# Moving the one-hot start-up duos to the front of the field order, with a plain duo order, an earlier first pair of sample batches and a new load split for the start-up tables

A Trainium2 kernel in raw Bass, reviewed for correctness before it was run.

## The reference

~~~python
import numpy as np
import jax
import jax.numpy as jnp
def _softmax(x, axis=-1):
    return jax.nn.softmax(x, axis=axis)
def _gelu(x):
    return jax.nn.gelu(x, approximate=True)
def _silu(x):
    return jax.nn.silu(x)
def _sigmoid(x):
    return jax.nn.sigmoid(x)
def _layernorm(x, axis=-1, eps=1e-05):
    m = jnp.mean(x, axis=axis, keepdims=True)
    v = jnp.var(x, axis=axis, keepdims=True)
    return (x - m) / jnp.sqrt(v + eps)
def _scatter_add(tgt, idx, src, axis=0):
    return tgt.at[idx].add(src)
def _segment_sum(src, seg, n):
    return jax.ops.segment_sum(src, seg, n)
kernel_name = 'mk_dlrm_tower_d1_rec_r8_851d7a'
def setup_inputs(seed: int=0):
    np.random.seed(seed)
    _w = jnp.asarray
    def _rec_inputs():
        import jax
        import jax.numpy as jnp
        _tk = jax.random.key(seed)
        dense_ctx = jax.random.normal(jax.random.fold_in(_tk, 190), (2048, 16), jnp.float32)
        ids = jnp.stack([jax.random.randint(jax.random.fold_in(_tk, 200 + f), (2048,), 0, v, jnp.int32) for f, v in enumerate([1000, 12500, 1250, 1250, 125000, 12500, 12500, 1000, 125000, 12500, 1000, 1000, 1000, 125000, 1000, 1250, 1250, 12500, 1000, 1250, 1000, 1000, 1250, 12500, 1250, 12500, 12500, 1000, 1250, 1000, 1000, 1000, 1000, 1000, 1000, 1000, 1000, 1000, 1000, 1000])], axis=1)
        tbl_0 = 0.05 * jax.random.normal(jax.random.fold_in(_tk, 500 + 0), (1000, 64), jnp.float32)
        tbl_1 = 0.05 * jax.random.normal(jax.random.fold_in(_tk, 500 + 1), (12500, 64), jnp.float32)
        tbl_2 = 0.05 * jax.random.normal(jax.random.fold_in(_tk, 500 + 2), (1250, 64), jnp.float32)
        tbl_3 = 0.05 * jax.random.normal(jax.random.fold_in(_tk, 500 + 3), (1250, 64), jnp.float32)
        tbl_4 = 0.05 * jax.random.normal(jax.random.fold_in(_tk, 500 + 4), (125000, 64), jnp.float32)
        tbl_5 = 0.05 * jax.random.normal(jax.random.fold_in(_tk, 500 + 5), (12500, 64), jnp.float32)
        tbl_6 = 0.05 * jax.random.normal(jax.random.fold_in(_tk, 500 + 6), (12500, 64), jnp.float32)
        tbl_7 = 0.05 * jax.random.normal(jax.random.fold_in(_tk, 500 + 7), (1000, 64), jnp.float32)
        tbl_8 = 0.05 * jax.random.normal(jax.random.fold_in(_tk, 500 + 8), (125000, 64), jnp.float32)
        tbl_9 = 0.05 * jax.random.normal(jax.random.fold_in(_tk, 500 + 9), (12500, 64), jnp.float32)
        tbl_10 = 0.05 * jax.random.normal(jax.random.fold_in(_tk, 500 + 10), (1000, 64), jnp.float32)
        tbl_11 = 0.05 * jax.random.normal(jax.random.fold_in(_tk, 500 + 11), (1000, 64), jnp.float32)
        tbl_12 = 0.05 * jax.random.normal(jax.random.fold_in(_tk, 500 + 12), (1000, 64), jnp.float32)
        tbl_13 = 0.05 * jax.random.normal(jax.random.fold_in(_tk, 500 + 13), (125000, 64), jnp.float32)
        tbl_14 = 0.05 * jax.random.normal(jax.random.fold_in(_tk, 500 + 14), (1000, 64), jnp.float32)
        tbl_15 = 0.05 * jax.random.normal(jax.random.fold_in(_tk, 500 + 15), (1250, 64), jnp.float32)
        tbl_16 = 0.05 * jax.random.normal(jax.random.fold_in(_tk, 500 + 16), (1250, 64), jnp.float32)
        tbl_17 = 0.05 * jax.random.normal(jax.random.fold_in(_tk, 500 + 17), (12500, 64), jnp.float32)
        tbl_18 = 0.05 * jax.random.normal(jax.random.fold_in(_tk, 500 + 18), (1000, 64), jnp.float32)
        tbl_19 = 0.05 * jax.random.normal(jax.random.fold_in(_tk, 500 + 19), (1250, 64), jnp.float32)
        tbl_20 = 0.05 * jax.random.normal(jax.random.fold_in(_tk, 500 + 20), (1000, 64), jnp.float32)
        tbl_21 = 0.05 * jax.random.normal(jax.random.fold_in(_tk, 500 + 21), (1000, 64), jnp.float32)
        tbl_22 = 0.05 * jax.random.normal(jax.random.fold_in(_tk, 500 + 22), (1250, 64), jnp.float32)
        tbl_23 = 0.05 * jax.random.normal(jax.random.fold_in(_tk, 500 + 23), (12500, 64), jnp.float32)
        tbl_24 = 0.05 * jax.random.normal(jax.random.fold_in(_tk, 500 + 24), (1250, 64), jnp.float32)
        tbl_25 = 0.05 * jax.random.normal(jax.random.fold_in(_tk, 500 + 25), (12500, 64), jnp.float32)
        tbl_26 = 0.05 * jax.random.normal(jax.random.fold_in(_tk, 500 + 26), (12500, 64), jnp.float32)
        tbl_27 = 0.05 * jax.random.normal(jax.random.fold_in(_tk, 500 + 27), (1000, 64), jnp.float32)
        tbl_28 = 0.05 * jax.random.normal(jax.random.fold_in(_tk, 500 + 28), (1250, 64), jnp.float32)
        tbl_29 = 0.05 * jax.random.normal(jax.random.fold_in(_tk, 500 + 29), (1000, 64), jnp.float32)
        tbl_30 = 0.05 * jax.random.normal(jax.random.fold_in(_tk, 500 + 30), (1000, 64), jnp.float32)
        tbl_31 = 0.05 * jax.random.normal(jax.random.fold_in(_tk, 500 + 31), (1000, 64), jnp.float32)
        tbl_32 = 0.05 * jax.random.normal(jax.random.fold_in(_tk, 500 + 32), (1000, 64), jnp.float32)
        tbl_33 = 0.05 * jax.random.normal(jax.random.fold_in(_tk, 500 + 33), (1000, 64), jnp.float32)
        tbl_34 = 0.05 * jax.random.normal(jax.random.fold_in(_tk, 500 + 34), (1000, 64), jnp.float32)
        tbl_35 = 0.05 * jax.random.normal(jax.random.fold_in(_tk, 500 + 35), (1000, 64), jnp.float32)
        tbl_36 = 0.05 * jax.random.normal(jax.random.fold_in(_tk, 500 + 36), (1000, 64), jnp.float32)
        tbl_37 = 0.05 * jax.random.normal(jax.random.fold_in(_tk, 500 + 37), (1000, 64), jnp.float32)
        tbl_38 = 0.05 * jax.random.normal(jax.random.fold_in(_tk, 500 + 38), (1000, 64), jnp.float32)
        tbl_39 = 0.05 * jax.random.normal(jax.random.fold_in(_tk, 500 + 39), (1000, 64), jnp.float32)
        _rk = jax.random.fold_in(_tk, 7)
        W_top1 = 0.0354441 * jax.random.normal(jax.random.fold_in(_tk, 801), (796, 512), jnp.float32)
        W_top2 = 0.0441942 * jax.random.normal(jax.random.fold_in(_tk, 802), (512, 256), jnp.float32)
        W_top3 = 0.0625 * jax.random.normal(jax.random.fold_in(_tk, 803), (256, 1), jnp.float32)
        b_top1 = jnp.zeros((512,), jnp.float32)
        b_top2 = jnp.zeros((256,), jnp.float32)
        return (dense_ctx, ids, tbl_0, tbl_1, tbl_2, tbl_3, tbl_4, tbl_5, tbl_6, tbl_7, tbl_8, tbl_9, tbl_10, tbl_11, tbl_12, tbl_13, tbl_14, tbl_15, tbl_16, tbl_17, tbl_18, tbl_19, tbl_20, tbl_21, tbl_22, tbl_23, tbl_24, tbl_25, tbl_26, tbl_27, tbl_28, tbl_29, tbl_30, tbl_31, tbl_32, tbl_33, tbl_34, tbl_35, tbl_36, tbl_37, tbl_38, tbl_39, W_top1, b_top1, W_top2, b_top2, W_top3)
    dense_ctx, ids, tbl_0, tbl_1, tbl_2, tbl_3, tbl_4, tbl_5, tbl_6, tbl_7, tbl_8, tbl_9, tbl_10, tbl_11, tbl_12, tbl_13, tbl_14, tbl_15, tbl_16, tbl_17, tbl_18, tbl_19, tbl_20, tbl_21, tbl_22, tbl_23, tbl_24, tbl_25, tbl_26, tbl_27, tbl_28, tbl_29, tbl_30, tbl_31, tbl_32, tbl_33, tbl_34, tbl_35, tbl_36, tbl_37, tbl_38, tbl_39, W_top1, b_top1, W_top2, b_top2, W_top3 = _rec_inputs()
    def _L0_rec_setup():
        import jax, jax.numpy as jnp
        import numpy as np
        B, N, E = (1024, 40, 64)
        P = N * (N - 1) // 2
        def _pair_indices(n):
            row, col = ([], [])
            for i in range(n - 1):
                for j in range(i + 1, n):
                    row.append(i)
                    col.append(j)
            return (np.asarray(row), np.asarray(col))
        key = jax.random.key(seed)
        k1, k2 = jax.random.split(key)
        inputs = jax.random.normal(k1, (B, N, E), dtype=jnp.float32)
        std = float(np.sqrt(2.0 / (E + E)))
        param = jax.random.normal(k2, (E, P, E), dtype=jnp.float32) * std
        return {'inputs': inputs, 'param': param}
    _L0_rec_all = _L0_rec_setup()
    _L0_rec_in = {k: v for k, v in _L0_rec_all.items() if k in ('param',)}
    del _L0_rec_all
    return {'dense_ctx': dense_ctx, 'ids': ids, 'tbl_0': tbl_0, 'tbl_1': tbl_1, 'tbl_2': tbl_2, 'tbl_3': tbl_3, 'tbl_4': tbl_4, 'tbl_5': tbl_5, 'tbl_6': tbl_6, 'tbl_7': tbl_7, 'tbl_8': tbl_8, 'tbl_9': tbl_9, 'tbl_10': tbl_10, 'tbl_11': tbl_11, 'tbl_12': tbl_12, 'tbl_13': tbl_13, 'tbl_14': tbl_14, 'tbl_15': tbl_15, 'tbl_16': tbl_16, 'tbl_17': tbl_17, 'tbl_18': tbl_18, 'tbl_19': tbl_19, 'tbl_20': tbl_20, 'tbl_21': tbl_21, 'tbl_22': tbl_22, 'tbl_23': tbl_23, 'tbl_24': tbl_24, 'tbl_25': tbl_25, 'tbl_26': tbl_26, 'tbl_27': tbl_27, 'tbl_28': tbl_28, 'tbl_29': tbl_29, 'tbl_30': tbl_30, 'tbl_31': tbl_31, 'tbl_32': tbl_32, 'tbl_33': tbl_33, 'tbl_34': tbl_34, 'tbl_35': tbl_35, 'tbl_36': tbl_36, 'tbl_37': tbl_37, 'tbl_38': tbl_38, 'tbl_39': tbl_39, 'W_top1': W_top1, 'b_top1': b_top1, 'W_top2': W_top2, 'b_top2': b_top2, 'W_top3': W_top3, 'L0_rec_param': _L0_rec_in['param']}
def reference(dense_ctx, ids, tbl_0, tbl_1, tbl_2, tbl_3, tbl_4, tbl_5, tbl_6, tbl_7, tbl_8, tbl_9, tbl_10, tbl_11, tbl_12, tbl_13, tbl_14, tbl_15, tbl_16, tbl_17, tbl_18, tbl_19, tbl_20, tbl_21, tbl_22, tbl_23, tbl_24, tbl_25, tbl_26, tbl_27, tbl_28, tbl_29, tbl_30, tbl_31, tbl_32, tbl_33, tbl_34, tbl_35, tbl_36, tbl_37, tbl_38, tbl_39, W_top1, b_top1, W_top2, b_top2, W_top3, L0_rec_param):
    import jax
    import jax.numpy as jnp
    def _L0_rec_ref(inputs, param):
        import jax, jax.numpy as jnp
        import numpy as np
        B, N, E = (1024, 40, 64)
        P = N * (N - 1) // 2
        def _pair_indices(n):
            row, col = ([], [])
            for i in range(n - 1):
                for j in range(i + 1, n):
                    row.append(i)
                    col.append(j)
            return (np.asarray(row), np.asarray(col))
        n = inputs.shape[1]
        rowidx, colidx = _pair_indices(n)
        p = inputs[:, rowidx]
        q = inputs[:, colidx]
        out = jnp.einsum('bie,fie,bif->bi', p, param, q)
        return out[:, None, :]
    e = jnp.stack([tbl_0[ids[:, 0]], tbl_1[ids[:, 1]], tbl_2[ids[:, 2]], tbl_3[ids[:, 3]], tbl_4[ids[:, 4]], tbl_5[ids[:, 5]], tbl_6[ids[:, 6]], tbl_7[ids[:, 7]], tbl_8[ids[:, 8]], tbl_9[ids[:, 9]], tbl_10[ids[:, 10]], tbl_11[ids[:, 11]], tbl_12[ids[:, 12]], tbl_13[ids[:, 13]], tbl_14[ids[:, 14]], tbl_15[ids[:, 15]], tbl_16[ids[:, 16]], tbl_17[ids[:, 17]], tbl_18[ids[:, 18]], tbl_19[ids[:, 19]], tbl_20[ids[:, 20]], tbl_21[ids[:, 21]], tbl_22[ids[:, 22]], tbl_23[ids[:, 23]], tbl_24[ids[:, 24]], tbl_25[ids[:, 25]], tbl_26[ids[:, 26]], tbl_27[ids[:, 27]], tbl_28[ids[:, 28]], tbl_29[ids[:, 29]], tbl_30[ids[:, 30]], tbl_31[ids[:, 31]], tbl_32[ids[:, 32]], tbl_33[ids[:, 33]], tbl_34[ids[:, 34]], tbl_35[ids[:, 35]], tbl_36[ids[:, 36]], tbl_37[ids[:, 37]], tbl_38[ids[:, 38]], tbl_39[ids[:, 39]]], axis=1)
    z = _L0_rec_ref(e, L0_rec_param)
    z = z.reshape(z.shape[0], -1)
    h = jnp.concatenate([z, dense_ctx], axis=1)
    h = jnp.maximum(h @ W_top1 + b_top1, 0.0)
    h = jnp.maximum(h @ W_top2 + b_top2, 0.0)
    y = h @ W_top3
    return y
_drawn_inputs = setup_inputs
def setup_inputs(seed=0):
    import zlib
    import numpy as np
    out = dict(_drawn_inputs(seed))
    spreads = {'b_top1': (0.0, 0.1), 'b_top2': (0.0, 0.1)}
    factors = {}
    for name, (base, spread) in spreads.items():
        noise = np.random.default_rng([zlib.crc32(name.encode()), seed]).standard_normal(out[name].shape)
        drawn = base * np.exp(spread * noise) if base else spread * noise
        out[name] = jnp.asarray(drawn.astype(out[name].dtype))
    for name, factor in factors.items():
        out[name] = (out[name] * factor).astype(out[name].dtype)
    return out
~~~

## The kernel before

This version passed the check below.

~~~python
from contextlib import ExitStack
from itertools import product
import concourse.bass as bass
import numpy as np
from concourse import mybir
F32 = mybir.dt.float32
I32 = mybir.dt.int32
ALU = mybir.AluOpType
ACT = mybir.ActivationFunctionType
AX = mybir.AxisListType
P = 128
FIELDS = 40
E = 64
B = 2048
CH = 512
NCH = B // CH
BT = CH // P
DENSE = 16
H1, H2 = 512, 256
DUOS = FIELDS // 2
FIELD_AT = list(range(8)) + list(range(34, 40)) + list(range(8, 34))
HOT = [4, 5, 6]
VOCAB = 1000
PIECES = 8
PIECE = VOCAB // PIECES
RANKED = HOT + [0, 1, 7, 2, 3] + list(range(8, DUOS))
RANK = {d: n for n, d in enumerate(RANKED)}
ROWS = 8
ROW_DUOS = [[0, 1, 2, 3], [4, 5, 6, 7]]
KEPT = ROW_DUOS[0] + ROW_DUOS[1]
HALVES = len(ROW_DUOS)
SIDE = ROWS // 2
SECOND = 14
BATCH = 4
def rank(duos):
    return max(RANK[d] for d in duos)
SAMPLES = [(_m, 0) for _m in range(SIDE, DUOS)] + [(_m, 1) for _m in range(SECOND, DUOS)]
SAMPLES.sort(key=lambda x: (rank([x[0]] + ROW_DUOS[x[1]]), x))
FIELD_UNITS = []
for _m in range(DUOS):
    _done = [d for x, h in SAMPLES if x == _m for d in ROW_DUOS[h]]
    FIELD_UNITS += [("full", _m, _k) for _k in range(_m) if _k not in _done]
    if _m % 2:
        FIELD_UNITS.append(("diag", _m - 1, _m))
FIELD_UNITS.sort(key=lambda x: rank(x[1:]))
NF = len(FIELD_UNITS) // BATCH
NS = len(SAMPLES)
DVE_SUMS = [1, 4, 7, 9, 12, 15, 18, 20]
ACT_SUMS = [i for i in range(NS) if i not in DVE_SUMS]
BATCHES = []
for _j in range(NF):
    BATCHES.append(("fields", _j))
    while _j and sum(1 for x, _ in BATCHES if x == "samples") * (NF - 2) < NS * _j - NS:
        BATCHES.append(("samples", sum(1 for x, _ in BATCHES if x == "samples")))
NB = len(BATCHES)
NU = BATCH * NB
AT = {x: n for n, x in enumerate(BATCHES)}
assert NU == 200 and NF * BATCH == len(FIELD_UNITS)
QUADS = BATCH // 2
SLOTS = 16
GROUP_BATCHES = SLOTS // QUADS
FGROUPS = -(-NF // GROUP_BATCHES)
SGROUPS = -(-NS * 2 * ROWS // P)
PER_GROUP = P // (2 * ROWS)
GROUPS = [("fields", 0), ("samples", 0), ("fields", 1), ("samples", 1), ("fields", 2), ("samples", 2), ("fields", 3)]
NG = len(GROUPS)
GROUP_NO = {x: n for n, x in enumerate(GROUPS)}
assert NG == FGROUPS + SGROUPS
DENSE_ROW = 2 * (NF * QUADS - (FGROUPS - 1) * SLOTS)
assert DENSE_ROW + DENSE <= 32
SUM_PLACES = 2
RING = 3
PROD = 6
DPROD = 5
APROD = 6
SLACK = 1
LAYER_BATCHES = (9, 14, 19, 24, 29, 35, 41)
RAW = 4
STAGE = 4
ZS = 9
TURN = 10
LEAD = 12
FIRST_LEAD = 4
FIRST = {}
LAST = {}
for _b, (_kind, _x) in enumerate(BATCHES):
    for _i in range(BATCH):
        _u = BATCH * _b + _i
        if _kind == "fields":
            _used = FIELD_UNITS[BATCH * _x + _i][1:]
            for _d in _used:
                LAST[_d] = _u
        else:
            _m, _h = SAMPLES[_x]
            _used = [_m] + ROW_DUOS[_h]
            LAST[_m] = _u
        for _d in RANKED[: rank(_used) + 1]:
            FIRST.setdefault(_d, _u)
SUM_AT = {}
for _c in range(NCH):
    for _b, (_kind, _x) in enumerate(BATCHES):
        if _kind == "fields" and (_c, _x) != (NCH - 1, NF - 1):
            _next = BATCHES[(_b + 1) % NB][0]
            SUM_AT[NU * _c + BATCH * _b + (6 if _next == "samples" else 5)] = (_c, _x)
def apart(at):
    return not any(at - 4 <= x <= at for x in SUM_AT)
AUX_AT = {}
DUO_AT = {}
_at = -TURN
_early = min(FIRST[_d] - TURN * RANK[_d] for _d in RANKED)
for _c in range(NCH):
    for _d in RANKED:
        _at = max(_at + TURN - 1, NU * _c + TURN * RANK[_d] + _early - (LEAD if _c else FIRST_LEAD))
        _at = max(0, min(_at, NU * _c + FIRST[_d]))
        DUO_AT[_c, _d] = _at
        if _at < NU * _c + FIRST[_d] - 4:
            DUO_AT[_c, _d] = next((_at + u for u in (0, 1, -1, 2, -2, 3) if apart(_at + u)), _at)
        AUX_AT.setdefault(DUO_AT[_c, _d], []).append(("duo", _c, _d))
def clear(at):
    return not any(at - 5 < x < at + 4 for x in AUX_AT)
def place(at, use):
    AUX_AT.setdefault(next((u for u in range(at, at + 12) if clear(u)), at), []).append(use)
for _n, _d in enumerate(HOT):
    place(NU // 8 + 20 * _n, ("back", 0, _d))
LAYERS = [("h1", 0), ("h1", 1), ("h1", 2), ("h1", 3), ("h2", 0), ("h2", 1), ("y", 0)]
for _c in range(NCH - 1):
    for _b, (_x, _n) in zip(LAYER_BATCHES, LAYERS):
        place(NU * (_c + 1) + BATCH * _b, (_x, _c, _n))
REDUCE_AT = {}
ROOM = {"h1": 5, "h2": 3}
_waiting = []
for _n in range(NCH * NU):
    _c, _u = divmod(_n, NU)
    _kind, _x = BATCHES[_u // BATCH]
    if _kind == "samples" and _x in DVE_SUMS:
        _waiting.append((_c, _x, _u % BATCH))
    _room = (_n in SUM_AT) + sum(ROOM.get(x[0], 0) for x in AUX_AT.get(_n + 1, ()))
    if _n == NCH * NU - 1 or len(_waiting) == DPROD:
        _room = max(_room, len(_waiting) if _n == NCH * NU - 1 else 1)
    for _ in range(min(_room, len(_waiting))):
        REDUCE_AT.setdefault(_n, []).append(_waiting.pop(0))
ACT_AT = {}
_at = 0
for _c in range(NCH):
    for _i in ACT_SUMS:
        for _t in range(BATCH):
            _at = max(_at + 3, 4 * (NB * _c + AT["samples", _i] + 1) + 2 * _t + SLACK)
            ACT_AT.setdefault(_at // 4, []).append((_c, _i, _t))
_last = {}
for _n, _sums in ACT_AT.items():
    for _c, _i, _t in _sums:
        _last[_c, _i // PER_GROUP] = max(_last.get((_c, _i // PER_GROUP), 0), BATCH * _n + 6)
for _n, _sums in REDUCE_AT.items():
    for _c, _i, _t in _sums:
        _last[_c, _i // PER_GROUP] = max(_last.get((_c, _i // PER_GROUP), 0), _n + 4)
for _c, _g in sorted(_last):
    if (_c, _g) != (NCH - 1, SGROUPS - 1):
        place(_last[_c, _g], ("turn", _c, _g))
AUX = [x for at in sorted(AUX_AT) for x in AUX_AT[at]]
AUX_NO = {x: n for n, x in enumerate(AUX)}
PLACE = {}
FREED = {}
_until = []
for _c in range(NCH):
    for _d in [d for d in RANKED if d % 2 == 0]:
        _free = [n for n, last in enumerate(_until) if last + RING + 1 < DUO_AT[_c, _d]]
        _n = _free[0] if _free else len(_until)
        FREED[_c, _d] = _until[_n] if _free else None
        _until[_n : _n + 1] = [NU * _c + max(LAST[_d], LAST[_d + 1])]
        PLACE[_c, _d], PLACE[_c, _d + 1] = 2 * _n, 2 * _n + 1
PLACES = 2 * len(_until)
GATHERS = [(_c, _d) for _c in range(NCH) for _d in RANKED if _c or _d not in HOT]
STAGED = [x for x in GATHERS if x[1] not in KEPT]
def pair_index(r, c):
    return r * (2 * FIELDS - 1 - r) // 2 + c - r - 1
def fm_mlp_kernel(nc, dense_t, ids_t, hot_ids, tables, param_b, W1g, b1t, W2t, b2t, W3t, out):
    out_v = out.rearrange("(a n) o -> a (n o)", n=CH)
    with ExitStack() as ctx:
        def sb(name, shape, dt=F32):
            return ctx.enter_context(nc.sbuf_tensor(name, shape, dt))
        def sem(name):
            return ctx.enter_context(nc.semaphore(name))
        ident = sb("ident", [P, P])
        sel = sb("sel", [P, 62])
        idx = sb("idx", [P, NCH, FIELDS, BT], I32)
        kept = sb("kept", [P, 2, HALVES, BT, SIDE * P])
        stage = sb("stage", [P, STAGE, BT, P])
        emb = sb("emb", [P, PLACES, CH])
        raw = sb("raw", [P, RAW, BATCH * P])
        prod = sb("prod", [P, PROD, 2, CH])
        act_prod = sb("act_prod", [P, APROD, 2, CH])
        dve_prod = sb("dve_prod", [P, DPROD, 2, CH])
        sums = sb("sums", [P, BT, SUM_PLACES * P])
        z = sb("z", [P, ZS, CH])
        W1 = sb("W1", [P, NG, H1])
        W2 = sb("W2", [P, H1 // P, H2])
        W3 = sb("W3", [P, H2 // P])
        b1 = sb("b1", [P, H1 // P])
        b2 = sb("b2", [P, H2 // P])
        h1 = sb("h1", [P, H1 // P, CH])
        h2 = sb("h2", [P, H2 // P, CH])
        y_out = h1[0:1, 0, :]
        codes = sb("codes", [P, PIECES])
        ring = ctx.enter_context(nc.psum_tensor("ring", [P, RING, 2, CH], F32))
        z_ps = ctx.enter_context(nc.psum_tensor("z_ps", [P, CH], F32))
        aux = ctx.enter_context(nc.psum_tensor("aux", [P, CH], F32))
        first_idx_loaded = sem("first_idx_loaded")
        idx_loaded = sem("idx_loaded")
        hot_loaded = [sem(f"hot_loaded{i}") for i in range(len(HOT))]
        codes_made = sem("codes_made")
        hot_made = sem("hot_made")
        hot_used = sem("hot_used")
        consts_loaded = sem("consts_loaded")
        consts_made = sem("consts_made")
        ident_zero = sem("ident_zero")
        sel_zero = sem("sel_zero")
        sums_zero = sem("sums_zero")
        pool_waited = sem("pool_waited")
        kept_gathered = [[sem(f"kept_gathered{i}_{j}") for j in range(len(KEPT))] for i in range(2)]
        stage_gathered = [sem(f"stage_gathered{i}") for i in range(STAGE)]
        raw_loaded = [sem(f"raw_loaded{i}") for i in range(RAW)]
        unit_ready = sem("unit_ready")
        prod_done = sem("prod_done")
        act_reduced = sem("act_reduced")
        dve_reduced = sem("dve_reduced")
        group_summed = sem("group_summed")
        z_saved = sem("z_saved")
        dense_loaded = sem("dense_loaded")
        aux_ready = sem("aux_ready")
        aux_saved = sem("aux_saved")
        tail_ready = sem("tail_ready")
        tail_saved = sem("tail_saved")
        stored = sem("stored")
        def staged(c, d):
            if d in KEPT:
                half, at = divmod(KEPT.index(d), SIDE)
                return kept[:, c % 2, half, :, P * at : P * at + P], kept_gathered[c % 2][KEPT.index(d)], (
                    c // 2 - (d in HOT and c % 2 == 0)
                )
            n = STAGED.index((c, d))
            return stage[:, n % STAGE, :, :], stage_gathered[n % STAGE], n // STAGE
        def hot_table(j, side):
            at = j * 2 * 2 * CH + side * PIECES * E
            return act_prod.rearrange("p a b n -> p (a b n)")[0:PIECE, at : at + PIECES * E]
        def hot_id(j, side):
            at = (j * 2 + 1) * 2 * CH + side * CH
            return act_prod.bitcast(I32).rearrange("p a b n -> p (a b n)")[0:PIECE, at : at + CH]
        def one_hot(side, k):
            return (kept[0:PIECE, 1, k // BT, k % BT, :], z[0:PIECE, k, :])[side]
        def z_place(c, kind, g):
            return (NG * c + GROUP_NO[kind, g]) % ZS
        def z_tenant(c, kind, g):
            return (NG * c + GROUP_NO[kind, g] - ZS) // NG
        def sampled(c, i, t):
            by = DVE_SUMS if i in DVE_SUMS else ACT_SUMS
            return BT * (len(by) * c + by.index(i)) + t
        def group_end(c, by, g):
            return BT * (len(by) * c + sum(1 for i in by if i < PER_GROUP * (g + 1)))
        def sums_place(c, g):
            return P * ((SGROUPS * c + g) % SUM_PLACES)
        def sums_of(c, i):
            at = sums_place(c, i // PER_GROUP) + 2 * ROWS * (i % PER_GROUP)
            return slice(at, at + 2 * ROWS)
        def sums_tenant(c, i):
            return divmod(SGROUPS * c + i // PER_GROUP - SUM_PLACES, SGROUPS)
        def h1_bank(m):
            return ring[:, (NCH * NU - RING + m // 2) % RING, m % 2, :]
        def h2_bank(m):
            return ring[:, (NCH * NU - 1) % RING, m, :]
        block = ctx.enter_context(nc.Block())
        @block.sync
        def _(sp):
            def load_weights(n):
                if n >= RAW:
                    sp.wait_ge(unit_ready, BATCH * (n - RAW + 1))
                sp.dma_start(raw[:, n % RAW, :], param_b[n % NB]).then_inc(raw_loaded[n % RAW], 16)
            def load_dense(c):
                sp.wait_ge(z_saved, FGROUPS * (c + 1))
                sp.dma_start(
                    z[DENSE_ROW : DENSE_ROW + DENSE, z_place(c, "fields", FGROUPS - 1), :],
                    dense_t[:, CH * c : CH * c + CH],
                ).then_inc(dense_loaded, 16)
            sp.dma_start(idx[:, 0, :, :], ids_t[:, 0, :, :]).then_inc(first_idx_loaded, 16)
            for j, d in enumerate(HOT):
                for side in range(2):
                    sp.dma_start(hot_id(j, side), hot_ids[:, 2 * j + side, :]).then_inc(hot_loaded[j], 16)
                    sp.dma_start(
                        hot_table(j, side), tables[2 * d + side].rearrange("(p k) e -> p (k e)", k=PIECES)
                    ).then_inc(hot_loaded[j], 16)
            for n in range(RAW):
                load_weights(n)
            sp.dma_start(idx[:, 1:, :, :], ids_t[:, 1:, :, :]).then_inc(idx_loaded, 16)
            for n in range(RAW, 3 * RAW):
                load_weights(n)
            sp.dma_start(b1[:], b1t).then_inc(consts_loaded, 16)
            sp.dma_start(b2[:], b2t).then_inc(consts_loaded, 16)
            sp.dma_start(W3[:], W3t).then_inc(consts_loaded, 16)
            sp.dma_start(W1[:], W1g).then_inc(consts_loaded, 16)
            sp.dma_start(W2[:], W2t).then_inc(consts_loaded, 16)
            for n in range(3 * RAW, NCH * NB):
                load_weights(n)
                if n >= NB and n % NB == RAW + 1:
                    load_dense(n // NB - 1)
            load_dense(NCH - 1)
        @block.gpsimd
        def _(pool):
            pool.memset(ident[:], 0.0).then_inc(ident_zero, 1)
            pool.wait_ge(ident_zero, 1)
            pool.affine_select(
                out=ident[:], in_=ident[:], compare_op=ALU.not_equal, fill=1.0, base=0, pattern=[[-1, P]],
                channel_multiplier=1,
            ).then_inc(consts_made, 1)
            pool.iota(
                codes[:], pattern=[[1, PIECES]], base=0, channel_multiplier=PIECES, allow_small_or_imprecise_dtypes=True
            ).then_inc(codes_made, 1)
            pool.wait_ge(first_idx_loaded, 16)
            pool.sem_inc(pool_waited, 1)
            for n, (c, d) in enumerate(GATHERS):
                to, landed, times = staged(c, d)
                if n == DUOS - len(HOT):
                    pool.wait_ge(idx_loaded, 16)
                    pool.wait_ge(aux_ready, AUX_NO["duo", 0, HOT[-1]] + 1)
                if d in KEPT:
                    if c >= 2:
                        pool.wait_ge(prod_done, NU * (c - 2) + BATCH * (AT["samples", NS - 1] + 1))
                elif STAGED.index((c, d)) >= STAGE:
                    tenant = STAGED[STAGED.index((c, d)) - STAGE]
                    pool.wait_ge(aux_ready, AUX_NO["duo", tenant[0], tenant[1]] + 1)
                for i, (f, t) in enumerate(product((2 * d, 2 * d + 1), range(BT))):
                    if n and i == 0:
                        _, landed_last, times_last = staged(*GATHERS[n - 1])
                        pool.wait_ge(landed_last, 16 * 2 * BT * (times_last + 1))
                        pool.sem_inc(pool_waited, 1)
                    pool.indirect_dma_start(
                        to[:, t, E * (f % 2) : E * (f % 2) + E], None, tables[f],
                        bass.IndirectOffsetOnAxis(ap=idx[:, c, f, t : t + 1], axis=0),
                    ).then_inc(landed, 16)
        @block.scalar
        def _(act):
            def save_aux(kind, c, n):
                act.wait_ge(aux_ready, AUX_NO[kind, c, n] + 1)
                if kind == "duo":
                    if n % 2 == 0 and FREED[c, n] is not None:
                        act.wait_ge(prod_done, FREED[c, n] + 1)
                    act.activation(emb[:, PLACE[c, n], :], aux[:], ACT.Copy).then_inc(aux_saved, 1)
                elif kind == "back":
                    act.activation(staged(c, n)[0], aux.rearrange("p (t n) -> p t n", n=P), ACT.Copy).then_inc(aux_saved, 1)
                elif kind == "turn":
                    if z_tenant(c, "samples", n) >= 0:
                        act.wait_ge(aux_ready, AUX_NO["h1", z_tenant(c, "samples", n), H1 // P - 1] + 1)
                    act.activation(z[:, z_place(c, "samples", n), :], aux[:], ACT.Copy).then_inc(aux_saved, 1)
                elif kind == "h1":
                    if (c, n) == (0, 0):
                        act.wait_ge(consts_loaded, 16 * 5)
                    elif n == 0:
                        act.wait_ge(stored, 16 * c)
                    act.activation(h1[:, n, :], aux[:], ACT.Relu, bias=b1[:, n : n + 1]).then_inc(aux_saved, 1)
                elif kind == "h2":
                    act.activation(h2[:, n, :], aux[:], ACT.Relu, bias=b2[:, n : n + 1]).then_inc(aux_saved, 1)
                else:
                    act.activation(y_out, aux[0:1, :], ACT.Copy).then_inc(aux_saved, 1)
                    act.wait_ge(aux_saved, AUX_NO[kind, c, n] + 1)
                    act.dma_start(out_v[c : c + 1, :], y_out).then_inc(stored, 16)
            def save_z(c, g):
                act.wait_ge(group_summed, FGROUPS * c + g + 1)
                if z_tenant(c, "fields", g) >= 0:
                    act.wait_ge(aux_ready, AUX_NO["h1", z_tenant(c, "fields", g), H1 // P - 1] + 1)
                act.activation(z[:, z_place(c, "fields", g), :], z_ps[:], ACT.Copy).then_inc(z_saved, 1)
            def reduce(c, i, t):
                tenant = sums_tenant(c, i)
                if tenant[0] < 0:
                    act.wait_ge(sums_zero, 1)
                else:
                    act.wait_ge(aux_ready, AUX_NO["turn", tenant[0], tenant[1]] + 1)
                act.wait_ge(prod_done, NU * c + BATCH * AT["samples", i] + t + 1)
                for j in range(2 * ROWS):
                    at = E * (j % ROWS)
                    part = act_prod[:, sampled(c, i, t) % APROD, j // ROWS, at : at + E]
                    at = sums_of(c, i).start + j
                    op = act.activation(part, part, ACT.Copy, accum_out=sums[:, t, at : at + 1])
                op.then_inc(act_reduced, 1)
            for n in range(NCH * NB):
                for x in ACT_AT.get(n, ()):
                    reduce(*x)
                for u in range(BATCH * n, BATCH * n + BATCH):
                    for kind, c, i in AUX_AT.get(u, ()):
                        save_aux(kind, c, i)
                    if u in SUM_AT:
                        c, j = SUM_AT[u]
                        if j % GROUP_BATCHES == GROUP_BATCHES - 1 or j == NF - 1:
                            save_z(c, j // GROUP_BATCHES)
            last = NCH - 1
            for n in range(NCH * NB, max(ACT_AT) + 1):
                for x in ACT_AT.get(n, ()):
                    reduce(*x)
            save_z(last, FGROUPS - 1)
            act.wait_ge(tail_ready, 1)
            act.wait_ge(stored, 16 * last)
            act.activation(z[:, z_place(last, "samples", SGROUPS - 1), :], aux[:], ACT.Copy).then_inc(tail_saved, 1)
            for m in range(H1 // P):
                act.wait_ge(tail_ready, 1 + m + 1)
                act.activation(h1[:, m, :], h1_bank(m), ACT.Relu, bias=b1[:, m : m + 1]).then_inc(
                    tail_saved, 1
                )
            for m in range(H2 // P):
                act.wait_ge(tail_ready, 1 + H1 // P + m + 1)
                act.activation(h2[:, m, :], h2_bank(m), ACT.Relu, bias=b2[:, m : m + 1]).then_inc(tail_saved, 1)
            act.wait_ge(tail_ready, 1 + H1 // P + H2 // P + 1)
            act.activation(y_out, aux[0:1, :], ACT.Copy).then_inc(tail_saved, 1)
            act.wait_ge(tail_saved, 1 + H1 // P + H2 // P + 1)
            act.dma_start(out_v[last : last + 1, :], y_out).then_inc(stored, 16)
            act.wait_ge(stored, 16 * NCH)
        @block.vector
        def _(dve):
            def reduce(c, i, t):
                tenant = sums_tenant(c, i)
                if tenant[0] < 0:
                    dve.wait_ge(sums_zero, 1)
                else:
                    dve.wait_ge(aux_ready, AUX_NO["turn", tenant[0], tenant[1]] + 1)
                dve.wait_ge(prod_done, NU * c + BATCH * AT["samples", i] + t + 1)
                made = dve_prod[:, sampled(c, i, t) % DPROD, :, :].rearrange("p a (j e) -> p (a j) e", e=E)
                dve.tensor_reduce(sums[:, t, sums_of(c, i)], made, AX.X, ALU.add).then_inc(dve_reduced, 1)
            dve.memset(sums[:], 0.0).then_inc(sums_zero, 1)
            dve.memset(sel[:], 0.0).then_inc(sel_zero, 1)
            dve.wait_ge(sel_zero, 1)
            dve.memset(sel[0:E, 30:31], 1.0).then_inc(consts_made, 1)
            dve.memset(sel[E:P, 31:32], 1.0).then_inc(consts_made, 1)
            dve.wait_ge(codes_made, 1)
            for j in range(len(HOT)):
                dve.wait_ge(hot_loaded[j], 16 * 4)
                for k, side in product(range(PIECES), range(2)):
                    i = 2 * k + side
                    if j and i == 2 * PIECES - 1:
                        dve.wait_ge(aux_ready, AUX_NO["duo", 0, HOT[j - 1]] + 1)
                    elif j:
                        dve.wait_ge(hot_used, (2 * PIECES - 1) * (j - 1) + i + 1)
                    dve.tensor_scalar(
                        one_hot(side, k), hot_id(j, side), codes[0:PIECE, k : k + 1], None, ALU.is_equal
                    ).then_inc(hot_made, 1)
            for n in range(NCH * NU):
                c, u = divmod(n, NU)
                kind, x = BATCHES[u // BATCH]
                t = u % BATCH
                dve.wait_ge(unit_ready, n + 1)
                if kind == "fields":
                    shape, m, k = FIELD_UNITS[BATCH * x + t]
                    if shape == "full":
                        by = emb[:, PLACE[c, k] : PLACE[c, k] + 1, :].to_broadcast([P, 2, CH])
                    else:
                        by = emb[:, PLACE[c, m] : PLACE[c, m] + 2, :]
                    to = prod[:, (BATCH * (NF * c + x) + t) % PROD, :, :]
                else:
                    by = kept[:, c % 2, SAMPLES[x][1], t : t + 1, :].to_broadcast([P, 2, CH])
                    if c == 0 and SAMPLES[x][1] == 1:
                        dve.wait_ge(aux_saved, AUX_NO["back", 0, HOT[-1]] + 1)
                    made = sampled(c, x, t)
                    if x in ACT_SUMS:
                        if made >= APROD:
                            dve.wait_ge(act_reduced, made - APROD + 1)
                        to = act_prod[:, made % APROD, :, :]
                    else:
                        if made >= DPROD:
                            dve.wait_ge(dve_reduced, made - DPROD + 1)
                        to = dve_prod[:, made % DPROD, :, :]
                dve.tensor_tensor(to, ring[:, n % RING, :, :], by, ALU.mult).then_inc(prod_done, 1)
                for x in REDUCE_AT.get(n, ()):
                    reduce(*x)
        @block.tensor
        def _(pe):
            pe.wait_ge(consts_made, 3)
            def layer1(to, c, m, groups):
                for g in groups:
                    mm = pe.matmul(
                        to, W1[:, g, P * m : P * m + P], z[:, (NG * c + g) % ZS, :], start=(g == 0), stop=(g == NG - 1)
                    )
                return mm
            def layer2(to, m, groups):
                for g in groups:
                    mm = pe.matmul(
                        to, W2[:, g, P * m : P * m + P], h1[:, g, :], start=(g == 0), stop=(g == H1 // P - 1)
                    )
                return mm
            def layer3(to, groups):
                for g in groups:
                    mm = pe.matmul(to, W3[:, g : g + 1], h2[:, g, :], start=(g == 0), stop=(g == H2 // P - 1))
                return mm
            def turn_sums(c, g):
                pe.wait_ge(act_reduced, group_end(c, ACT_SUMS, g))
                pe.wait_ge(dve_reduced, group_end(c, DVE_SUMS, g))
                for t in range(BT):
                    mm = pe.transpose(aux[:, P * t : P * t + P], sums[:, t, sums_place(c, g) : sums_place(c, g) + P], ident[:])
                return mm
            def spare_bank(kind, c, n):
                no = AUX_NO[kind, c, n]
                if no:
                    pe.wait_ge(aux_saved, no)
                if kind == "duo" and c == 0 and n in HOT:
                    j = HOT.index(n)
                    pe.wait_ge(hot_loaded[j], 16 * 4)
                    for k, side in product(range(PIECES), range(2)):
                        pe.wait_ge(hot_made, 2 * (PIECES * j + k) + side + 1)
                        mm = pe.matmul(
                            aux[E * side : E * side + E, :], hot_table(j, side)[:, E * k : E * k + E],
                            one_hot(side, k), start=(k == 0), stop=(k == PIECES - 1),
                        )
                        if (k, side) != (PIECES - 1, 1):
                            mm.then_inc(hot_used, 1)
                elif kind == "duo":
                    source, landed, times = staged(c, n)
                    pe.wait_ge(landed, 16 * 2 * BT * (times + 1))
                    for t in range(BT):
                        mm = pe.transpose(aux[:, P * t : P * t + P], source[:, t, :], ident[:])
                elif kind == "back":
                    for t in range(BT):
                        mm = pe.transpose(
                            aux[:, P * t : P * t + P], emb[:, PLACE[c, n], P * t : P * t + P], ident[:]
                        )
                elif kind == "turn":
                    mm = turn_sums(c, n)
                elif kind == "h1":
                    if n == 0:
                        pe.wait_ge(consts_loaded, 16 * 5)
                        pe.wait_ge(dense_loaded, 16 * (c + 1))
                    mm = layer1(aux[:], c, n, range(NG))
                elif kind == "h2":
                    mm = layer2(aux[:], n, range(H1 // P))
                else:
                    mm = layer3(aux[0:1, :], range(H2 // P))
                mm.then_inc(aux_ready, 1)
            def make_unit(n):
                c, u = divmod(n, NU)
                kind, x = BATCHES[u // BATCH]
                t = u % BATCH
                at = n // BATCH
                if t == 0:
                    pe.wait_ge(raw_loaded[at % RAW], 16 * (at // RAW + 1))
                newest = max([RANK[d] for d in RANKED if FIRST[d] == u], default=-1)
                if newest >= 0:
                    pe.wait_ge(aux_saved, AUX_NO["duo", c, RANKED[newest]] + 1)
                if n >= RING:
                    pe.wait_ge(prod_done, n - RING + 1)
                if kind == "fields":
                    shape, m, k = FIELD_UNITS[BATCH * x + t]
                    odd = m if shape == "full" else k
                    w = raw[:, at % RAW, P * t : P * t + P]
                    pe.matmul(ring[:, n % RING, 0, :], w[0:E], emb[0:E, PLACE[c, m], :], start=True, stop=True)
                    pe.matmul(
                        ring[:, n % RING, 1, :], w[E:P], emb[E:P, PLACE[c, odd], :], start=True, stop=True
                    ).then_inc(unit_ready, 1)
                else:
                    columns = emb[:, PLACE[c, SAMPLES[x][0]], P * t : P * t + P]
                    pe.matmul(ring[:, n % RING, 0, :], columns[0:E], raw[0:E, at % RAW, :], start=True, stop=True)
                    pe.matmul(
                        ring[:, n % RING, 1, :], columns[E:P], raw[E:P, at % RAW, :], start=True, stop=True
                    ).then_inc(unit_ready, 1)
            def sum_batch(c, j):
                pe.wait_ge(prod_done, NU * c + BATCH * (AT["fields", j] + 1))
                g = j // GROUP_BATCHES
                if j % GROUP_BATCHES == 0 and c + g:
                    pe.wait_ge(z_saved, FGROUPS * c + g)
                for i in range(QUADS):
                    slot = (QUADS * j + i) % SLOTS
                    for q in range(4):
                        mm = pe.matmul(
                            z_ps[32 * q : 32 * q + 32, :], sel[:, 30 - 2 * slot : 62 - 2 * slot],
                            prod[:, (BATCH * (NF * c + j) + 2 * i + q // 2) % PROD, q % 2, :],
                            start=(slot == 0), stop=(slot == SLOTS - 1 or (j == NF - 1 and i == QUADS - 1)),
                        )
                if j % GROUP_BATCHES == GROUP_BATCHES - 1 or j == NF - 1:
                    mm.then_inc(group_summed, 1)
            for n in range(NCH * NU):
                for kind, c, i in AUX_AT.get(n, ()):
                    spare_bank(kind, c, i)
                make_unit(n)
                if n in SUM_AT:
                    sum_batch(*SUM_AT[n])
            last = NCH - 1
            pe.wait_ge(z_saved, FGROUPS * NCH - 1)
            pe.wait_ge(aux_saved, len(AUX))
            for m in range(H1 // P - 1):
                if m == 0:
                    pe.wait_ge(prod_done, NCH * NU - 2)
                elif m == 1:
                    sum_batch(last, NF - 1)
                layer1(h1_bank(m), last, m, range(NG - 2))
            turn_sums(last, SGROUPS - 1).then_inc(tail_ready, 1)
            m = H1 // P - 1
            layer1(h1_bank(m), last, m, range(NG - 2))
            pe.wait_ge(tail_saved, 1)
            pe.wait_ge(dense_loaded, 16 * NCH)
            for m in range(H1 // P):
                layer1(h1_bank(m), last, m, range(NG - 2, NG)).then_inc(tail_ready, 1)
            for m in range(H2 // P):
                if m == 0:
                    for g in range(H1 // P):
                        pe.wait_ge(tail_saved, 1 + g + 1)
                        mm = layer2(h2_bank(m), m, [g])
                else:
                    mm = layer2(h2_bank(m), m, range(H1 // P))
                mm.then_inc(tail_ready, 1)
            for g in range(H2 // P):
                pe.wait_ge(tail_saved, 1 + H1 // P + g + 1)
                mm = layer3(aux[0:1, :], [g])
            mm.then_inc(tail_ready, 1)
def kernel(**inputs):
    import concourse.bacc as bacc
    from concourse.bass_utils import run_bass_kernel_spmd
    nc = bacc.Bacc("TRN2", target_bir_lowering=False, num_devices=1)
    W = {k: np.asarray(v) for k, v in inputs.items()}
    param = W["L0_rec_param"]
    param_b = np.zeros((NB, 2, E, BATCH, 2, E), param.dtype)
    W1g = np.zeros((P, NG, H1), W["W_top1"].dtype)
    def pair(r, c):
        a, b = FIELD_AT[r], FIELD_AT[c]
        return pair_index(min(a, b), max(a, b))
    def of_pair(r, c):
        w = param[:, pair(r, c)]
        return w if FIELD_AT[r] < FIELD_AT[c] else w.T
    for b, (kind, x) in enumerate(BATCHES):
        for i, side in product(range(BATCH), range(2)):
            if kind == "samples":
                for h in range(2):
                    m, half = SAMPLES[x]
                    r, c = 2 * ROW_DUOS[half][i] + h, 2 * m + side
                    param_b[b, side, :, i, h] = of_pair(r, c)
                    g, row = divmod(2 * ROWS * x + ROWS * side + 2 * i + h, P)
                    W1g[row, GROUP_NO["samples", g]] = W["W_top1"][pair(r, c)]
                continue
            shape, m, k = FIELD_UNITS[BATCH * x + i]
            q, j = divmod(2 * (BATCH * x + i) + side, 4)
            g, slot = divmod(q, SLOTS)
            for h in range(2):
                row = 32 * j + 2 * slot + h
                if shape == "full":
                    r, c = 2 * k + h, 2 * m + side
                    param_b[b, side, :, i, h] = of_pair(r, c)
                elif side == 0 and h == 1:
                    r, c = 2 * m, 2 * m + 1
                    param_b[b, side, :, i, h] = of_pair(r, c).T
                elif side == 1 and h == 0:
                    r, c = 2 * k, 2 * k + 1
                    param_b[b, side, :, i, h] = of_pair(r, c)
                else:
                    continue
                W1g[row, GROUP_NO["fields", g]] = W["W_top1"][pair(r, c)]
    W1g[DENSE_ROW : DENSE_ROW + DENSE, NG - 1] = W["W_top1"][-DENSE:]
    ids = W["ids"][:, FIELD_AT]
    hot_fields = [2 * d + side for d in HOT for side in range(2)]
    arrays = {
        "dense_t": np.ascontiguousarray(W["dense_ctx"].T),
        "ids_t": np.ascontiguousarray(ids.reshape(NCH, BT, P, FIELDS).transpose(2, 0, 3, 1)),
        "hot_ids": np.ascontiguousarray(np.broadcast_to(ids[:CH, hot_fields].T, (PIECE, len(hot_fields), CH))),
        "param_b": param_b.reshape(NB, P, BATCH * P),
        "W1g": W1g,
        "b1t": np.ascontiguousarray(W["b_top1"].reshape(H1 // P, P).T),
        "W2t": np.ascontiguousarray(W["W_top2"].reshape(H1 // P, P, H2).transpose(1, 0, 2)),
        "b2t": np.ascontiguousarray(W["b_top2"].reshape(H2 // P, P).T),
        "W3t": np.ascontiguousarray(W["W_top3"].reshape(H2 // P, P).T),
    }
    for f in range(FIELDS):
        arrays[f"tbl_{f}"] = np.ascontiguousarray(W[f"tbl_{f}"])
    ap = {
        name: nc.dram_tensor(name, a.shape, mybir.dt.from_np(a.dtype), kind="ExternalInput").ap()
        for name, a in arrays.items()
    }
    out = nc.dram_tensor("out", (B, 1), F32, kind="ExternalOutput").ap()
    tables = [ap[f"tbl_{f}"] for f in FIELD_AT]
    fm_mlp_kernel(
        nc, ap["dense_t"], ap["ids_t"], ap["hot_ids"], tables, ap["param_b"], ap["W1g"], ap["b1t"], ap["W2t"],
        ap["b2t"], ap["W3t"], out,
    )
    r = run_bass_kernel_spmd(nc, [arrays], core_ids=[0])
    return r.results[0]["out"]
~~~

## The change

The change puts six 1000-row fields, 34 to 39, at positions 0 to 5, so the duos built by one-hot matmul are simply duos 0, 1 and 2. The separate ranking of duos is no longer needed, and units, gathers and places follow duo order. Two sample batches now run straight after the second field batch, with the transposes back into `kept` issued at units 3, 5 and 6 to feed them. The start-up ids load on all 128 partitions, and each table loads as 112 plus 13 partitions, so that these DMAs spread over more engines.

~~~diff
--- before.py
+++ after.py
@@ -17,42 +17,42 @@
 BT = CH // P
 DENSE = 16
 H1, H2 = 512, 256
 DUOS = FIELDS // 2
-FIELD_AT = list(range(8)) + list(range(34, 40)) + list(range(8, 34))
-HOT = [4, 5, 6]
+FIELD_AT = list(range(34, 40)) + list(range(34))
+HOT = [0, 1, 2]
 VOCAB = 1000
 PIECES = 8
 PIECE = VOCAB // PIECES
-RANKED = HOT + [0, 1, 7, 2, 3] + list(range(8, DUOS))
-RANK = {d: n for n, d in enumerate(RANKED)}
+MOST = PIECE // 16 * 16
 ROWS = 8
 ROW_DUOS = [[0, 1, 2, 3], [4, 5, 6, 7]]
 KEPT = ROW_DUOS[0] + ROW_DUOS[1]
 HALVES = len(ROW_DUOS)
 SIDE = ROWS // 2
 SECOND = 14
 BATCH = 4
-def rank(duos):
-    return max(RANK[d] for d in duos)
 SAMPLES = [(_m, 0) for _m in range(SIDE, DUOS)] + [(_m, 1) for _m in range(SECOND, DUOS)]
-SAMPLES.sort(key=lambda x: (rank([x[0]] + ROW_DUOS[x[1]]), x))
+SAMPLES.sort()
 FIELD_UNITS = []
 for _m in range(DUOS):
     _done = [d for x, h in SAMPLES if x == _m for d in ROW_DUOS[h]]
     FIELD_UNITS += [("full", _m, _k) for _k in range(_m) if _k not in _done]
     if _m % 2:
         FIELD_UNITS.append(("diag", _m - 1, _m))
-FIELD_UNITS.sort(key=lambda x: rank(x[1:]))
 NF = len(FIELD_UNITS) // BATCH
 NS = len(SAMPLES)
 DVE_SUMS = [1, 4, 7, 9, 12, 15, 18, 20]
 ACT_SUMS = [i for i in range(NS) if i not in DVE_SUMS]
+EARLY = 2
+LATE = 18
 BATCHES = []
+_made = 0
 for _j in range(NF):
     BATCHES.append(("fields", _j))
-    while _j and sum(1 for x, _ in BATCHES if x == "samples") * (NF - 2) < NS * _j - NS:
-        BATCHES.append(("samples", sum(1 for x, _ in BATCHES if x == "samples")))
+    while _made < NS and (_made < EARLY if _j == 1 else _made * (NF - 2) < NS * _j - LATE):
+        BATCHES.append(("samples", _made))
+        _made += 1
 NB = len(BATCHES)
 NU = BATCH * NB
 AT = {x: n for n, x in enumerate(BATCHES)}
 assert NU == 200 and NF * BATCH == len(FIELD_UNITS)
@@ -90,12 +90,11 @@
             _used = FIELD_UNITS[BATCH * _x + _i][1:]
             for _d in _used:
                 LAST[_d] = _u
         else:
-            _m, _h = SAMPLES[_x]
-            _used = [_m] + ROW_DUOS[_h]
-            LAST[_m] = _u
-        for _d in RANKED[: rank(_used) + 1]:
+            _used = SAMPLES[_x][:1]
+            LAST[_used[0]] = _u
+        for _d in range(max(_used) + 1):
             FIRST.setdefault(_d, _u)
 SUM_AT = {}
 for _c in range(NCH):
     for _b, (_kind, _x) in enumerate(BATCHES):
@@ -106,12 +105,12 @@
     return not any(at - 4 <= x <= at for x in SUM_AT)
 AUX_AT = {}
 DUO_AT = {}
 _at = -TURN
-_early = min(FIRST[_d] - TURN * RANK[_d] for _d in RANKED)
+_early = min(FIRST[_d] - TURN * _d for _d in range(DUOS))
 for _c in range(NCH):
-    for _d in RANKED:
-        _at = max(_at + TURN - 1, NU * _c + TURN * RANK[_d] + _early - (LEAD if _c else FIRST_LEAD))
+    for _d in range(DUOS):
+        _at = max(_at + TURN - 1, NU * _c + TURN * _d + _early - (LEAD if _c else FIRST_LEAD))
         _at = max(0, min(_at, NU * _c + FIRST[_d]))
         DUO_AT[_c, _d] = _at
         if _at < NU * _c + FIRST[_d] - 4:
             DUO_AT[_c, _d] = next((_at + u for u in (0, 1, -1, 2, -2, 3) if apart(_at + u)), _at)
@@ -119,10 +118,11 @@
 def clear(at):
     return not any(at - 5 < x < at + 4 for x in AUX_AT)
 def place(at, use):
     AUX_AT.setdefault(next((u for u in range(at, at + 12) if clear(u)), at), []).append(use)
-for _n, _d in enumerate(HOT):
-    place(NU // 8 + 20 * _n, ("back", 0, _d))
+BACK_AT = (3, 5, 6)
+for _at, _d in zip(BACK_AT, HOT):
+    AUX_AT.setdefault(_at, []).append(("back", 0, _d))
 LAYERS = [("h1", 0), ("h1", 1), ("h1", 2), ("h1", 3), ("h2", 0), ("h2", 1), ("y", 0)]
 for _c in range(NCH - 1):
     for _b, (_x, _n) in zip(LAYER_BATCHES, LAYERS):
         place(NU * (_c + 1) + BATCH * _b, (_x, _c, _n))
@@ -161,16 +161,16 @@
 PLACE = {}
 FREED = {}
 _until = []
 for _c in range(NCH):
-    for _d in [d for d in RANKED if d % 2 == 0]:
+    for _d in range(0, DUOS, 2):
         _free = [n for n, last in enumerate(_until) if last + RING + 1 < DUO_AT[_c, _d]]
         _n = _free[0] if _free else len(_until)
         FREED[_c, _d] = _until[_n] if _free else None
         _until[_n : _n + 1] = [NU * _c + max(LAST[_d], LAST[_d + 1])]
         PLACE[_c, _d], PLACE[_c, _d + 1] = 2 * _n, 2 * _n + 1
 PLACES = 2 * len(_until)
-GATHERS = [(_c, _d) for _c in range(NCH) for _d in RANKED if _c or _d not in HOT]
+GATHERS = [(_c, _d) for _c in range(NCH) for _d in range(DUOS) if _c or _d not in HOT]
 STAGED = [x for x in GATHERS if x[1] not in KEPT]
 def pair_index(r, c):
     return r * (2 * FIELDS - 1 - r) // 2 + c - r - 1
 def fm_mlp_kernel(nc, dense_t, ids_t, hot_ids, tables, param_b, W1g, b1t, W2t, b2t, W3t, out):
@@ -243,9 +243,9 @@
             at = j * 2 * 2 * CH + side * PIECES * E
             return act_prod.rearrange("p a b n -> p (a b n)")[0:PIECE, at : at + PIECES * E]
         def hot_id(j, side):
             at = (j * 2 + 1) * 2 * CH + side * CH
-            return act_prod.bitcast(I32).rearrange("p a b n -> p (a b n)")[0:PIECE, at : at + CH]
+            return act_prod.bitcast(I32).rearrange("p a b n -> p (a b n)")[:, at : at + CH]
         def one_hot(side, k):
             return (kept[0:PIECE, 1, k // BT, k % BT, :], z[0:PIECE, k, :])[side]
         def z_place(c, kind, g):
             return (NG * c + GROUP_NO[kind, g]) % ZS
@@ -283,11 +283,11 @@
             sp.dma_start(idx[:, 0, :, :], ids_t[:, 0, :, :]).then_inc(first_idx_loaded, 16)
             for j, d in enumerate(HOT):
                 for side in range(2):
                     sp.dma_start(hot_id(j, side), hot_ids[:, 2 * j + side, :]).then_inc(hot_loaded[j], 16)
-                    sp.dma_start(
-                        hot_table(j, side), tables[2 * d + side].rearrange("(p k) e -> p (k e)", k=PIECES)
-                    ).then_inc(hot_loaded[j], 16)
+                    whole = tables[2 * d + side].rearrange("(p k) e -> p (k e)", k=PIECES)
+                    for at, to in ((0, MOST), (MOST, PIECE)):
+                        sp.dma_start(hot_table(j, side)[at:to], whole[at:to]).then_inc(hot_loaded[j], 16)
             for n in range(RAW):
                 load_weights(n)
             sp.dma_start(idx[:, 1:, :, :], ids_t[:, 1:, :, :]).then_inc(idx_loaded, 16)
             for n in range(RAW, 3 * RAW):
@@ -427,17 +427,17 @@
             dve.memset(sel[0:E, 30:31], 1.0).then_inc(consts_made, 1)
             dve.memset(sel[E:P, 31:32], 1.0).then_inc(consts_made, 1)
             dve.wait_ge(codes_made, 1)
             for j in range(len(HOT)):
-                dve.wait_ge(hot_loaded[j], 16 * 4)
+                dve.wait_ge(hot_loaded[j], 16 * 6)
                 for k, side in product(range(PIECES), range(2)):
                     i = 2 * k + side
                     if j and i == 2 * PIECES - 1:
                         dve.wait_ge(aux_ready, AUX_NO["duo", 0, HOT[j - 1]] + 1)
                     elif j:
                         dve.wait_ge(hot_used, (2 * PIECES - 1) * (j - 1) + i + 1)
                     dve.tensor_scalar(
-                        one_hot(side, k), hot_id(j, side), codes[0:PIECE, k : k + 1], None, ALU.is_equal
+                        one_hot(side, k), hot_id(j, side)[0:PIECE], codes[0:PIECE, k : k + 1], None, ALU.is_equal
                     ).then_inc(hot_made, 1)
             for n in range(NCH * NU):
                 c, u = divmod(n, NU)
                 kind, x = BATCHES[u // BATCH]
@@ -451,9 +451,9 @@
                         by = emb[:, PLACE[c, m] : PLACE[c, m] + 2, :]
                     to = prod[:, (BATCH * (NF * c + x) + t) % PROD, :, :]
                 else:
                     by = kept[:, c % 2, SAMPLES[x][1], t : t + 1, :].to_broadcast([P, 2, CH])
-                    if c == 0 and SAMPLES[x][1] == 1:
+                    if (c, x, t) == (0, 0, 0):
                         dve.wait_ge(aux_saved, AUX_NO["back", 0, HOT[-1]] + 1)
                     made = sampled(c, x, t)
                     if x in ACT_SUMS:
                         if made >= APROD:
@@ -496,9 +496,9 @@
                 if no:
                     pe.wait_ge(aux_saved, no)
                 if kind == "duo" and c == 0 and n in HOT:
                     j = HOT.index(n)
-                    pe.wait_ge(hot_loaded[j], 16 * 4)
+                    pe.wait_ge(hot_loaded[j], 16 * 6)
                     for k, side in product(range(PIECES), range(2)):
                         pe.wait_ge(hot_made, 2 * (PIECES * j + k) + side + 1)
                         mm = pe.matmul(
                             aux[E * side : E * side + E, :], hot_table(j, side)[:, E * k : E * k + E],
@@ -534,11 +534,11 @@
                 t = u % BATCH
                 at = n // BATCH
                 if t == 0:
                     pe.wait_ge(raw_loaded[at % RAW], 16 * (at // RAW + 1))
-                newest = max([RANK[d] for d in RANKED if FIRST[d] == u], default=-1)
-                if newest >= 0:
-                    pe.wait_ge(aux_saved, AUX_NO["duo", c, RANKED[newest]] + 1)
+                newest = max([d for d in range(DUOS) if FIRST[d] == u], default=0)
+                if newest:
+                    pe.wait_ge(aux_saved, AUX_NO["duo", c, newest] + 1)
                 if n >= RING:
                     pe.wait_ge(prod_done, n - RING + 1)
                 if kind == "fields":
                     shape, m, k = FIELD_UNITS[BATCH * x + t]
@@ -649,9 +649,9 @@
     hot_fields = [2 * d + side for d in HOT for side in range(2)]
     arrays = {
         "dense_t": np.ascontiguousarray(W["dense_ctx"].T),
         "ids_t": np.ascontiguousarray(ids.reshape(NCH, BT, P, FIELDS).transpose(2, 0, 3, 1)),
-        "hot_ids": np.ascontiguousarray(np.broadcast_to(ids[:CH, hot_fields].T, (PIECE, len(hot_fields), CH))),
+        "hot_ids": np.ascontiguousarray(np.broadcast_to(ids[:CH, hot_fields].T, (P, len(hot_fields), CH))),
         "param_b": param_b.reshape(NB, P, BATCH * P),
         "W1g": W1g,
         "b1t": np.ascontiguousarray(W["b_top1"].reshape(H1 // P, P).T),
         "W2t": np.ascontiguousarray(W["W_top2"].reshape(H1 // P, P, H2).transpose(1, 0, 2)),
~~~

## The check

The check is the build for the chip, then a run in the instruction-level simulator with its race detector on. The run must end, and the outputs must be finite and agree with the reference within bounds. The ways it can end:

A. it passes
B. a data race: two accesses to the same memory (SBUF, PSUM or DRAM) that nothing orders, a PSUM bank conflict among them
C. a semaphore race: a wait that different increments can meet, or an increment or clear that is not ordered with a wait and can change what the wait sees
D. deadlock or hang: instructions wait on each other for ever, whether the build finds the cycle, the simulator stops, or the run times out
E. NaN or inf turns up in an output or on the way
F. wrong values: finite, but they differ from the reference by more than the check allows
G. a read of memory that was never written or still holds another tile's data, or an access out of bounds
H. the build refuses the kernel: no space, an operand or instruction that the hardware rules do not allow, or a check of the builder such as low-precision accumulation
I. the chip stops the program with an error

## The review, before the run

**Schedule, rebuilt by hand.** `FIELD_UNITS` holds 112 units, so `NF` is 28. With `NS` at 22, the batch loop gives F0 F1 S0 S1 F2 F3 F4 S2 F5 S3 … F26 S21 F27. That is 50 batches and 200 units, so the assertion holds. `FIRST` for duos 0 to 8 is 0, 0, 2, 4, 8, 12, 18, 20, 24. In chunk 0 the duos are placed at exactly those units.

**Least trusted place: the start, up to the first sample (unit 8).** The aux order is duo0, duo1, duo2, back0, duo3, back1, back2, duo4.
- Each back reads an `emb` place that ACT has already saved, because `spare_bank` waits `pe.wait_ge(aux_saved, no)`.
- DVE's wait at `(c, x, t) == (0, 0, 0)` asks for `aux_saved` of 7. ACT reaches it because PE gets to unit 6 with `prod_done` of only 4.
- Later samples follow in DVE order.
- Duo 3's part of `kept` is ordered by PE's `landed` wait at unit 4, then `unit_ready`.
- Dropping `ROW_DUOS` from `_used` is safe. Row duos 0–3 lie below m ≥ 4, and 4–7 below m ≥ 14, and `range(max(_used) + 1)` covers them.

**Hot loop.** DVE makes all 48 one-hots before its unit loop. PE needs them at units 0, 0 and 2, and `make_unit` needs `prod_done` only from unit 3. There is no cycle.

**`hot_loaded`.** Each side has one id DMA and two table DMAs, six per duo. Both waits are `16 * 6`, the full total. Pieces 0:112 and 112:125 are disjoint. `hot_ids` is now `P` rows, matching `hot_id`, and the compare slices `[0:PIECE]`.

**`act_prod` reuse.** S0 writes it at unit 8. PE's last hot-table read is at unit 2, ordered by `unit_ready`. DVE itself waited for the id loads, including rows 125–127.

**`kept` side 1 and `z` as one-hot space.** The first chunk-1 gather is n = 17 = `DUOS - len(HOT)`, and it waits for duo (0, 2). The first `z` save is at unit 54. For hot duos in chunk 2, `times` is 0, which is correct.

**`emb` places.**
- Duos 0 and 1 now die at unit 5, and 2 and 3 at unit 7. Duo 6 (unit 18) takes place 0 with `FREED` 5, and duo 8 (unit 24) takes place 2 with `FREED` 7.
- The back reads at 3, 5 and 6 are not in `LAST`, but PE runs them before units 5 and 7. `prod_done` of 6 and 8 therefore covers them.
- Chunk 1 needs three more pairs and later chunks none, so `PLACES` is 18. The old order also needs 18. Total SBUF is about 212,280 bytes, under 208 KiB.

**`prod` ring of 6.** A field batch summed at 4b+5 or 4b+6 precedes the unit that overwrites it. This was checked for F0/F1, F1/S0/S1/F2, F2/F3/F4 and F27/F0.

**Sample product rings.** The DVE queue never holds more than four after a step, so `dve_reduced` cannot block its own engine. ACT reductions lag by at most four units. The six slots free before DVE needs them.

**`sums` and turns.** Turns in chunk 0 fall at 102, 174 and 215. Group reuse starts at 153 or later, 213 and 285, so each comes after its tenant's turn.

**`z` ring.** h1(0,3) stays at 296, and chunk 1's second field group saves at 313.

**Gathers and stages.** Gather order equals duo order. Stage tenants are four staged duos back. `kept` reuse waits for `prod_done` of 196 plus 200 per chunk.

**Host layout.** `of_pair` transposes whenever `FIELD_AT[r]` exceeds `FIELD_AT[c]`, and `pair` takes min and max, so the new order keeps weights and W1 rows right. Positions 0–5 are fields 34–39, all with 1000 rows. No use of `RANK` remains.

**Numerics.** Everything stays fp32, with only the accumulation order changed.

A 89%, B 3%, C 1%, D 3%, E 0.5%, F 1.5%, G 1%, H 1%, I 0%.

Forecast: A

## The result

The version passed the check. It also gave the right result on a Trainium2 chip.

## Which parts matter

Each of these was run through the same check:

- the change without its part at lines 431 to 455 (from `dve.wait_ge(hot_loaded[j], 16 * 4)`) of the kernel before: was refused by the build ("AssertionError: tensor_scalar partition size mismatch: AP[0] has 125 partitions, AP[1] has 128 partitions /   line 669, in kernel: fm_mlp_kernel( /   line 413, in fm_mlp_kernel: @block.vector")

## Why

The run settles that the version holds: it passed the check and was right on a chip. Why it holds is mostly a reading of the code, because only one part was removed in a run.

**Compare on 125 partitions.** `hot_id` now returns all 128 partitions, while `one_hot` stays at `0:PIECE`, which is 125. The call therefore slices `hot_id(j, side)[0:PIECE]`. Without that part the build stopped with "tensor_scalar partition size mismatch: AP[0] has 125 partitions, AP[1] has 128 partitions". That run also put back the old `16 * 4` wait on the vector engine and the old condition before the samples. The build stopped first, so it says nothing about those two.

**Load counts.** Each hot duo now has six DMAs: two id loads and four table pieces. Each adds 16, so both `wait_ge(hot_loaded[j], 16 * 6)` lines ask for the full 96. A wait left at 64 could pass with table or id bytes still in flight (not run). The pieces 0:112 and 112:125 cover all 125 rows without overlap.

**Back transposes before the first sample.** S0 starts at unit 8 and reads duos 0 to 3 from `kept`. The first aux uses in order are duo 0, duo 1, duo 2, back 0, duo 3, back 1, back 2, duo 4.
- The wait at `(c, x, t) == (0, 0, 0)` asks for `aux_saved` of 7, which is back 2's save. PE issues back 2 at unit 6, having needed `prod_done` of only 4, so this wait closes no circle.
- At unit 8 PE itself waits for `aux_saved` of 7 before duo 4, and for 8 inside `make_unit`. By reading, `unit_ready` already carries this order to the vector engine.
- Duo 3 is ordered by PE's `landed` wait at unit 4.

The new wait and `BACK_AT` belong together. With the old places, 25 or later, the vector engine would stop at unit 8 for a save that comes after PE's unit 11. PE would stop at unit 11, which needs `prod_done` of 9 while only 8 is reached. That is a deadlock by count (not run).

**`act_prod` reused earlier.** S0 overwrites the hot tables and ids of duos 0 and 1 from unit 8, and S2 those of duo 2 from unit 28. PE's last read of them is duo 2, at unit 2, ordered through `unit_ready`. The vector engine has itself waited for all six loads, including id rows 125 to 127 that nobody reads.

**`emb` places.** The pair of duos 0 and 1 is last used at unit 5. Duo 6 takes their place at unit 18, and ACT waits for `prod_done` of 6. The back reads at units 3 and 5 are missing from `LAST`, but PE issues them before unit 5's matmul, so that count covers them.

**Space.** With 18 places the buffers take 212,280 bytes a partition. The SBUF page of the Trainium skill gives about 208 KiB usable, about 212,800 bytes, so about 500 bytes remain. One more pair needs 4,096 and would not fit.

**Not settled.** No run removed the new order, `BACK_AT`, the two `16 * 6` waits one at a time, or the split loads. No timing is shown, so any gain is open.

## On a chip

A simulator pass alone would leave open how the chip's own DMA completion times and engine overlap treat the early start; here the stated chip run gave the right result, which covers that run. Whether 128 and 112 partitions load faster rests only on the DMA page's rule for the number of engines, and no measurement is shown.

## The review in hindsight

The forecast was right. The step that decided it was tracing the start by number: the aux order, "ACT reaches it because PE gets to unit 6 with `prod_done` of only 4", and six loads against "`16 * 6`, the full total". It also matched the new 128-row `hot_id` with the `[0:PIECE]` slice, the pairing that the run with that part left out shows to be required.

It named the vector engine's wait at the first sample as the guard, and did not mention that PE's own `aux_saved` wait at unit 8 already orders the same saves before `unit_ready`.

Some claims came without their count, such as "`PLACES` is 18" and "ACT reductions lag by at most four units". By `ACT_AT` the second does not hold: S0's product of unit 11 is placed at 22, so ACT reduces it in the group before unit 20, nine units later; the waits on `act_reduced` keep that safe. The SBUF total is correct, but the review did not say that it leaves only about 500 bytes, which made the place count matter more than its one line suggests.

## What to carry to other kernels

When a schedule moves a consumer earlier, recount in each engine's code order that the producer is issued before the point where the consumer's wait blocks it, and move the wait and the producer together. When one load is split, update every wait on its semaphore to the new full total, since a partial DMA count does not tell which bytes have landed. When a helper's slice is widened, check each instruction that pairs it with a narrower operand; here the build refused 125 against 128 partitions.
